# A change to a kernel

A Trainium2 kernel in raw Bass. Each change is traced through the code before it is run; then its result is given, and at the end why.

## The inputs

From the reference program:

~~~python
kernel_name = 'mk_decoder_preln_d2_seqx_r4_165c09'
~~~

The reference program's inputs, by name, type and shape:

~~~text
x: float32 [16, 128, 256]
ctx_1024: float32 [16, 128, 256]
itok_Bx1xSx1_0_63: int32 [16, 1, 128, 1]
mask_BxSxS2_bf0: bool [16, 128, 128]
L0_attn_qk: float32 [256, 256]
L0_attn_ov: float32 [256, 256]
L0_xattn_Wq: float32 [256, 256]
L0_xattn_bq: float32 [256]
L0_xattn_Wk: float32 [256, 256]
L0_xattn_bk: float32 [256]
L0_xattn_Wv: float32 [256, 256]
L0_xattn_bv: float32 [256]
L0_ffn_w_router: float32 [256, 16]
L0_ffn_b_router: float32 [16]
L0_ffn_w1: float32 [1024, 256]
L0_ffn_b1: float32 [1024]
L0_ffn_w2: float32 [256, 1024]
L0_ffn_b2: float32 [256]
L1_attn_w_qkv: float32 [768, 256]
L1_attn_b_qkv: float32 [768]
L1_attn_w_o: float32 [256, 256]
L1_attn_b_o: float32 [256]
L1_xattn_ln_q_w: float32 [256]
L1_xattn_ln_q_b: float32 [256]
L1_xattn_w_q: float32 [256, 256]
L1_xattn_b_q: float32 [256]
L1_xattn_ln_k_w: float32 [256]
L1_xattn_ln_k_b: float32 [256]
L1_xattn_w_k: float32 [256, 256]
L1_xattn_b_k: float32 [256]
L1_xattn_ln_v_w: float32 [256]
L1_xattn_ln_v_b: float32 [256]
L1_xattn_w_v: float32 [256, 256]
L1_xattn_b_v: float32 [256]
L1_xattn_ln_o_w: float32 [256]
L1_xattn_ln_o_b: float32 [256]
L1_xattn_w_o: float32 [256, 256]
L1_xattn_b_o: float32 [256]
L1_ffn_gate_weight: float32 [8, 256]
L1_ffn_w_gate: float32 [8, 128, 256]
L1_ffn_w_up: float32 [8, 128, 256]
L1_ffn_w_down: float32 [8, 256, 128]
L1_ffn_ws_gate: float32 [256, 256]
L1_ffn_ws_up: float32 [256, 256]
L1_ffn_ws_down: float32 [256, 256]
~~~

## The kernel

This version passes the check below. Parts that the changes do not touch are left out, as marked.

~~~python
from contextlib import ExitStack
import numpy as np
import concourse.bass as bass
from concourse import mybir
P = 128
F32 = mybir.dt.float32
BF16 = mybir.dt.bfloat16
F16 = mybir.dt.float16
U8 = mybir.dt.uint8
I32 = mybir.dt.int32
ALU = mybir.AluOpType
ACT = mybir.ActivationFunctionType
AX = mybir.AxisListType
B, S, D = 16, 128, 256
C = D // P
H, DH = 16, 16
PAIRS = B // 2
# ... lines 18 to 34 left out
for _name, _n in (("bq0", C), ("bk0", C), ("b1", FF), ("bq1", C), ("bk1", C), ("gq", C), ("gk", C),
                  ("gv", C), ("go", C), ("even", 1), ("odd", 1), ("place", B), ("lane", 1)):
    VEC[_name] = (sum(n for _, n in VEC.values()), _n)
NVEC = sum(n for _, n in VEC.values())
ROWS = {}
for _name, _n in (("bv0", D), ("br", NB), ("b2", D), ("bv1", D), ("bo1", D), ("bxq", D), ("bxk", D),
                  ("bxv", D), ("bxo", D), ("cosq", DH), ("sinq", DH), ("cosk", DH), ("sink", DH), ("region", E), ("steps", REGION // P),
                  ("upto", E * E), ("tile", TILES), ("tile128", TILES)):
    ROWS[_name] = (sum(n for _, n in ROWS.values()), _n)
NROW = sum(n for _, n in ROWS.values())
def program(nc, x, ctxT, ctx, tokq, tokk, mask, ident, causal, vec, rows, lnb, before, blank,
# ... lines 46 to 48 left out
    with stack:
# ... lines 50 to 53 left out
        X = sb("X", [P, B, D])
# ... lines 55 to 146 left out
        sgt = [pT0[1][:, r, :] for r in two]
        yt = [pr[r][:].rearrange("p a s -> p (a s)")[:, 0:D] for r in range(4)]
        flat = [t[:].rearrange("p a s -> p (a s)") for t in pT]
        flat += [va[r // 2][:, r % 2].rearrange("p h d -> p (h d)") for r in range(4)]
        flat += [hT[r // 4][:].rearrange("p a b -> p (a b)")[:, (r % 4) * 2 * D:(r % 4 + 1) * 2 * D] for r in range(8)]
        routed = [t.rearrange("p (k d) -> p k d", k=2) for t in flat]
        lg = sb("lg", [P, 2, NB])
        lmx = sb("lmx", [P, 2])
        lsh = sb("lsh", [P, 2, NB])
        le = sb("le", [P, 2, NB + 8 - TOPB])
        ls = sb("ls", [P, 2, E + 8 - TOPE])
        tops5 = sb("tops5", [P, 2, 8])
        kept5 = sb("kept5", [P, 2, E + 8 - TOPE])
        top = sb("top", [P, 2, 8])
        tops = sb("tops", [P, 2, 8])
        kept = sb("kept", [P, 2, NB + 8 - TOPB])
        nm = sb("nm", [P, 2, P])
        nmT = [mask4[:].rearrange("p b s -> p (b s)").bitcast(F32)[:, r * T:(r + 1) * T] for r in two]
        keep = [[t[:].rearrange("p a s -> p (a s)").rearrange("p (c t) -> p c t", t=T) for t in ring] for ring in (pr, pT)]
        sg = [t[:].rearrange("p j s -> p (j s)") for t in sh]
        hm = [t[:].rearrange("p b s -> p (b s)").bitcast(F32)[:, r * T:(r + 1) * T] for t in (mb0, mb1) for r in range(4)]
        diag = Wx[:].rearrange("p i c d -> p (i c d)")
        diag = [diag[:, i * P:(i + 1) * P] for i in range(2 * TOPE * (PAIRS - AHEAD))]
        bst5 = sb("bst5", [P, 2, 6])
        mv5 = [sb(f"mv5{r}", [P, 2, 2]) for r in two]
        ve5, rstd5 = sb("ve5", [P, 2]), [sb(f"rstd5{r}", [P, 2]) for r in two]
        eg, eg1 = sb("eg", [P, 2, E]), sb("eg1", [P, 2, E])
        best = sb("best", [P, B, 8])
        den, dene, deni = sb("den", [P, B]), sb("dene", [P, B]), sb("deni", [P, B])
        share, comb = sb("share", [P, B, TOPE]), sb("comb", [P, B, TOPE])
        picked = [sb(f"picked{r}", [P, 2, E], BF16) for r in two]
        picked_sum = sb("picked_sum", [P, E], BF16)
        counted = sb("counted", [P, PAIRS + 1, E], BF16)
        strict = sb("strict", [P, P])
        spots, first = sb("spots", [P, 2, E]), sb("first", [P, 2, E])
        both, one = sb("both", [P, 2]), sb("one", [P, 2])
        slot_of = sb("slot_of", [P, PAIRS, 2, TOPE], I32)
        cnt, reach = sb("cnt", [P, E]), sb("reach", [P, E])
        flat = pr[0][:].rearrange("p a s -> p (a s)")
        over_step = flat[:, 0:E * (REGION // P)].rearrange("p (e m) -> p e m", e=E)
        over_upto = flat[:, E * (REGION // P):E * (REGION // P) + E * E].rearrange("p (a e) -> p a e", a=E)
        flat = [t[:].rearrange("p a s -> p (a s)")[:, 0:TILES * (E - 1)].rearrange("p (t e) -> p t e", e=E - 1) for t in pr[1:3]]
        behind, tiles_behind = flat
        many = sb("many", [P, E])
        flat = mask4[:].rearrange("p b s -> p (b s)")
        who_at, row_at, ids = (flat[:, i * TILES:(i + 1) * TILES] for i in range(3))
        who, gone, base, row, lane_row = (flat[:, i * TILES:(i + 1) * TILES].bitcast(F32) for i in range(3, 8))
        zero = sb("zero", [P, 1])
        def sems(names):
            return [sem(n) for n in names.split()]
        s_x0, s_x1, s_x2, s_x3, s_const, s_mask, s_out = sems("s_x0 s_x1 s_x2 s_x3 s_const s_mask s_out")
        s_still, s_ov = sems("s_still s_ov")
        s_ct, s_cx = sems("s_ct0 s_ct1"), sems("s_cx0 s_cx1")
        s_w = [sem(f"s_w{f}") for f in range(6)]
        s_small, s_zero, s_ones, s_bf, s_eq, s_mb, s_folded = sems("s_small s_zero s_ones s_bf s_eq s_mb s_folded")
        st_done, mv_done, ve_done, rstd_done, xn_done = sems("st_done mv_done ve_done rstd_done xn_done")
        xadd, xmid, heads_added = sems("xadd xmid heads_added")
        mx0_done, nmx0_done, sm0_done, ri0_done = sems("mx0_done nmx0_done sm0_done ri0_done")
        mx_done, ri_done, kM_done, masked_done = sems("mx_done ri_done kM_done masked_done")
        cst_done, cmv_done, cve_done, crs_done = sems("cst_done cmv_done cve_done crs_done")
        rc_done, rk_done, rq_done = sems("rc_done rk_done rq_done")
        hst_done, hmv_done, hve_done, hrs_done = sems("hst_done hmv_done hve_done hrs_done")
        lmx_done, lsh_done, le_done, top_done, tops_done, kept_done, nm_done = sems(
            "lmx_done lsh_done le_done top_done tops_done kept_done nm_done")
        st5_done, mv5_done, ve5_done, rstd5_done, xn5_done, eg1_done, ls_done = sems(
            "st5_done mv5_done ve5_done rstd5_done xn5_done eg1_done ls_done")
        top5_done, tops5_done, kept5_done, picked_done, counted_done = sems(
            "top5_done tops5_done kept5_done picked_done counted_done")
        spots_done, first_done, one_done, slot_done = sems("spots_done first_done one_done slot_done")
        den_done, dene_done, deni_done, share_done, comb_done = sems(
            "den_done dene_done deni_done share_done comb_done")
        cnt_done, step_done, many_done, upto_done, reach_done, behind_done, who_done, base_done, row_done, tab_done = sems(
            "cnt_done step_done many_done upto_done reach_done behind_done who_done base_done row_done tab_done")
        s_counts, s_wgu, s_blank, s_init, ids_done, sgt_done, diag_done = sems("s_counts s_wgu s_blank s_init ids_done sgt_done diag_done")
        half_added, added = ([sem(f"{n}{p}") for p in range(AHEAD)] for n in ("half_added", "added"))
        s_scatter = [sem(f"s_scatter{r}") for r in range(4)]
        s_xt = [sem(f"s_xt{r}") for r in range(6)]
        s_yt = [sem(f"s_yt{r}") for r in range(4)]
        s_routed = [sem(f"s_routed{p}") for p in range(PAIRS)]
        s_kept, kept_hidden = sems("s_kept kept_hidden")
# ... lines 227 to 233 stand in the diff
        ATT = {1: 0, 3: 1, 4: 2}
        def stage(U):
            return U // PAIRS if 0 <= U < UNITS else None
        def whole(W):
            return 0 <= W < 5 * PAIRS
        def late(U, lag):
            return U - lag if 0 <= U - lag < PAIRS else None
        def attends(U):
            return stage(U) in ATT
# ... lines 243 to 248 stand in the diff
        def normed(W):
            return W + 1 if W < 4 * PAIRS else W + 1 - PAIRS
        def earlier(U, j):
            return (U, 0) if j else (U - 1, 1)
        turns = dict.fromkeys(RINGS, 0)
        spot = {}
        def begin(ring, *what):
            k, names = turns[ring], RINGS[ring]
            turns[ring] = k + 1
            spot[what] = names[k % len(names)], k // len(names) + 1
            return spot[what]
        def full(*what):
            b, n = spot[what]
            return filled[b], n
        def emptied(*what):
            b, n = spot[what]
            return drained[b], n
        def xp(p):
            return X[:, 2 * p:2 * p + 2, :]
        def xs(p, j):
            return X[:, 2 * p + j, :]
        def over(ap, n):
            return ap.unsqueeze(1).to_broadcast([P, n, ap.shape[1]])
        def along(ap, n):
            return ap.unsqueeze(2).to_broadcast([P, ap.shape[1], n])
        def four(b):
            return bank[b][:, :].rearrange("p (a s) -> p a s", a=4)
        def twice(b):
            return bank[b][:, :].rearrange("p (j d) -> p j d", j=2)
        def by_head(ap):
            return ap.rearrange("p j (h d) -> p (j h) d", d=DH)
        @block.tensor
        def _(pe):
            mm, tr = nc.tensor.matmul, nc.tensor.transpose
            def turn_pair(b, src):
                for c in range(C):
                    for j in two:
                        o = c * T + j * S
                        last = tr(bank[b][:, o:o + S], src[:, j, c * P:(c + 1) * P], idn[:])
                last.then_inc(filled[b], 1)
            def across(b, w, moving, col=0):
                for o in range(C):
                    for c in range(C):
                        last = mm(bank[b][:, o * T:(o + 1) * T], w[:, c, col + o * P:col + (o + 1) * P],
                                  moving[:, c, :], start=c == 0, stop=c == C - 1)
                last.then_inc(filled[b], 1)
            def along_tokens(b, still, w, n=D, col=0):
                for j in two:
                    for c in range(C):
                        last = mm(bank[b][:, j * n:(j + 1) * n], still[:, c, j * S:(j + 1) * S],
                                  w[:, c, col:col + n], start=c == 0, stop=c == C - 1)
                last.then_inc(filled[b], 1)
            def turn_x(W):
                b, n = begin("pj", "xT", W)
                pe.wait_ge(drained[b], n - 1)
                if stage(W) == 4:
                    pe.wait_ge(*emptied("o", W - PAIRS))
                    turn_pair(b, xp(W % PAIRS))
                else:
                    pe.wait_ge(xn_done, normed(W))
                    turn_pair(b, xn[W % 4])
            def query0(W):
                b, n = begin("pj", "q", W)
                pe.wait_ge(drained[b], n - 1)
                pe.wait_ge(*emptied("xT", W))
                across(b, Wqk, xnT[W % 3])
            def scores0(U):
                b, n = begin("sc", "s0", U)
                pe.wait_ge(drained[b], n - 1)
                pe.wait_ge(*emptied("q", U))
                for j in two:
                    s = slice(j * S, (j + 1) * S)
                    for c in range(C):
                        last = mm(bank[b][:, s], qT[U % 2][:, c, s], xnT[U % 3][:, c, s],
                                  start=c == 0, stop=c == C - 1)
                last.then_inc(filled[b], 1)
            def turn_probs0(U):
                b, n = begin("pj", "p0", U)
                pe.wait_ge(drained[b], n - 1)
                pe.wait_ge(sm0_done, U + 1)
# ... lines 329 to 346 left out
            def scores(U, j):
# ... lines 348 to 353 left out
                for n in range(4 * j, 4 * j + 4):
                    b, k = begin("sc", "s", U, n)
                    pe.wait_ge(drained[b], k - 1)
                    added = masks is not None and n not in DVE_MASKED[masking(U)]
# ... lines 358 to 596 left out
            def half(U, j):
                Z, k = earlier(U, j)
                f = stage(U)
                if f in ATT:
# ... lines 601 to 614 left out
                if f in ATT:
# ... lines 616 to 767 left out
            shared_up(4, 0)
            shared_up(4, 1)
            shared_down(3)
            shared_down(4)
            pe.wait_ge(tab_done, 3)
            pe.wait_ge(s_wgu, 16)
            at = {}
            for t in range(-2, TILES + 2):
                if 0 <= t < TILES:
                    expert_up(t, at[t])
                if 0 <= t + 1 < TILES:
                    at[t + 1] = pe.value_load(who_at[0:1, t + 1:t + 2], min_val=0, max_val=(E - 1) * D)
                if t + 2 < TILES:
                    turn_tile(t + 2)
                if t >= TILES:
                    shared_up(AHEAD, 0, (t - TILES,))
                if 0 <= t - 2:
                    expert_down(t - 2, at[t - 2])
                if 0 <= t - 1 < TILES:
                    turn_hidden(t - 1)
            for p in range(AHEAD, PAIRS):
                for e in range(SH):
                    if (p, e) != (AHEAD, 0):
                        shared_up(p, e)
            for p in range(AHEAD, PAIRS):
                shared_down(p)
            for p in range(AHEAD, PAIRS):
                routed_down(p)
        @block.vector
        def _(dve):
            v = nc.vector
            def stats(src, b, s_b, n):
                for j in two:
                    last = v.bn_stats(b[:, j, :], src(j))
                last.then_inc(s_b, 1)
                dve.wait_ge(s_b, n + 1)
            def averages(m, b, s_m):
                for j in two:
                    last = v.bn_aggr(m[:, j, :], b[:, j, :])
                last.then_inc(s_m, 1)
            def normalise(dst, src, m, s, done):
                for j in two:
                    last = v.tensor_scalar(dst[:, j, :], src(j), m[:, j, 0:1], s[:, j:j + 1],
                                           ALU.subtract, ALU.mult)
                last.then_inc(done, 1)
            def x_stats(W):
                f, p = W // PAIRS, W % PAIRS
                if f == 0:
                    dve.wait_ge((s_x0, s_x1, s_x2, s_x3)[min(p, 3)], 16)
                elif f == 2:
                    dve.wait_ge(heads_added, p + 1)
                else:
                    dve.wait_ge(*emptied({1: "o0", 3: "y2", 4: "o", 5: "o"}[f], W - PAIRS))
                stats(lambda j: xs(p, j), bst[W % 2], st_done, W)
                averages(mv[W % 2], bst[W % 2], mv_done)
            def x_norm(W):
                p = W % PAIRS
                dve.wait_ge(rstd_done, W + 1)
                normalise(xn[W % 4], lambda j: xs(p, j), mv[W % 2], rstd[W % 2], xn_done)
            def softmax0(U):
                r = U % 2
                b, n = spot["s0", U]
                if U == 0:
                    dve.wait_ge(s_const, 48)
                dve.wait_ge(filled[b], n)
                v.tensor_tensor(sh[r][:], bank[b][:, 0:T].rearrange("p (j s) -> p j s", j=2),
                                over(caus[:], 2), ALU.add).then_inc(drained[b], 1)
                dve.wait_ge(drained[b], n)
                v.tensor_reduce(mx0[r][:], sh[r][:], AX.X, ALU.max).then_inc(mx0_done, 1)
                dve.wait_ge(mx0_done, U + 1)
                v.tensor_scalar(nmx[r][:], mx0[r][:], -1.0 / 16.0, None, ALU.mult).then_inc(nmx0_done, 1)
            def inverse_sums0(U):
                dve.wait_ge(sm0_done, U + 1)
                v.reciprocal(rin0[U % 2][:], rsum[U % 2][:]).then_inc(ri0_done, 1)
            def residual0(U):
                b, n = spot["o0", U]
                dve.wait_ge(ri0_done, U + 1)
                dve.wait_ge(filled[b], n)
                for j in two:
                    last = v.scalar_tensor_tensor(xs(U, j), bank[b][:, j * D:(j + 1) * D],
# ... lines 848 to 856 stand in the diff
                dve.wait_ge(filled[b], k)
                side = {1: mb0, 4: mb1}[f][:, 2 * p + n // 4, :]
                v.tensor_tensor(four(b), four(b), over(side, 4), ALU.add).then_inc(masked_done, 1)
            def maxima(U, n):
                b, k = spot["s", U, n]
                dve.wait_ge(filled[b], k)
                if n in DVE_MASKED[masking(U)]:
                    dve.wait_ge(masked_done, masked(U, n))
                v.tensor_reduce(mx[n % 4][:], four(b), AX.X, ALU.max, negate=True).then_inc(mx_done, 1)
            def copy_probs(U, n):
                if n in ACT_TURNS[stage(U)]:
                    return
                b, k = spot["pT", U, n]
                dve.wait_ge(filled[b], k)
                v.tensor_copy(pT[n % 4][:], four(b)).then_inc(drained[b], 1)
            def norm_heads(U, j):
                b, k = spot["OT", U, j]
                src = bank[b][:, :].rearrange("p (h d) -> p h d", h=H)
                dve.wait_ge(filled[b], k)
                v.reciprocal(rin[j][:], src[:, :, DH:DH + 1].rearrange("p h o -> p (h o)")).then_inc(ri_done, 1)
                if U // PAIRS == 1:
                    dve.wait_ge(heads_added, max(U % PAIRS - 1, 0))
                dve.wait_ge(ri_done, 2 * att(U) + j + 1)
                v.tensor_tensor(hd[U % 2][:, j, :].rearrange("p (h d) -> p h d", h=H), src[:, :, 0:DH],
                                along(rin[j][:], DH), ALU.mult).then_inc(drained[b], 1)
            def values(W):
                b, k = spot["v", W]
                src = bank[b][:, :].rearrange("p (j h d) -> p j h d", j=2, h=H)
                dst = va[W % 2][:, :, :, 0:DH]
                dve.wait_ge(filled[b], k)
                if W // PAIRS == 4:
                    dve.wait_ge(crs_done, W % PAIRS + 1)
                    bias = bias4[:, 2, :].rearrange("p (h d) -> p h d", h=H)
                    for j in two:
                        last = v.scalar_tensor_tensor(dst[:, j], src[:, j], crs[W % PAIRS][:, j:j + 1], bias,
                                                      ALU.mult, ALU.add)
                    last.then_inc(drained[b], 1)
                else:
                    bias = R({1: "bv0", 3: "bv1"}[W // PAIRS]).rearrange("p (h d) -> p h d", h=H)
                    v.tensor_tensor(dst, src, bias.unsqueeze(1).to_broadcast([P, 2, H, DH]),
                                    ALU.add).then_inc(drained[b], 1)
            def queries(W, i):
                b, n = spot["q", W]
                dve.wait_ge(filled[b], n)
                for o in range(C):
                    last = v.tensor_scalar(qT[W % 2][:, o, :], bank[b][:, o * T:(o + 1) * T], (0.25, 0.0625)[i],
                                           bq[i][:, o:o + 1], ALU.mult, ALU.add)
                last.then_inc(drained[b], 1)
            def residual(what, U):
                f, p = U // PAIRS, U % PAIRS
                b, n = spot[what, U]
                dve.wait_ge(filled[b], n)
                dve.wait_ge(xadd, PAIRS * (f - 2) + p + 1)
                if f == 4:
                    dve.wait_ge(hrs_done, p + 1)
                    for j in two:
                        last = v.scalar_tensor_tensor(xs(p, j), bank[b][:, j * D:(j + 1) * D], hrs[p % 2][:, j:j + 1],
                                                      xs(p, j), ALU.mult, ALU.add)
                    last.then_inc(drained[b], 1)
                else:
                    v.tensor_tensor(xp(p), twice(b), xp(p), ALU.add).then_inc(drained[b], 1)
            def router_logits(W):
                b, n = spot["r", W]
                p = W % PAIRS
                dve.wait_ge(filled[b], n)
                v.tensor_tensor(lg[:], bank[b][:, 0:2 * NB].rearrange("p (j e) -> p j e", j=2),
                                over(R("br"), 2), ALU.add).then_inc(drained[b], 1)
                dve.wait_ge(drained[b], n)
                v.tensor_reduce(lmx[:], lg[:], AX.X, ALU.max).then_inc(lmx_done, 1)
                dve.wait_ge(lmx_done, p + 1)
                v.tensor_tensor(lsh[:], lg[:], along(lmx[:], NB), ALU.subtract).then_inc(lsh_done, 1)
            def router_choice(W):
                p = W % PAIRS
                dve.wait_ge(le_done, p + 1)
                for j in two:
                    last = v.max(top[:, j, :], le[:, j, :])
                last.then_inc(top_done, 1)
                dve.wait_ge(top_done, p + 1)
                v.tensor_copy(tops[:, :, 0:TOPB], top[:, :, 0:TOPB]).then_inc(tops_done, 1)
                dve.wait_ge(tops_done, p + 1)
# ... lines 937 to 1111 left out
            def half(U, j):
                f = stage(U)
                Z, k = earlier(U, j)
                if f in ATT:
                    for n in range(4 * j, 4 * j + 4):
                        if n not in DVE_MASKED[masking(U)]:
# ... lines 1118 to 1124 left out
                    for n in range(4 * j, 4 * j + 4):
                        if n in DVE_MASKED[masking(U)]:
                            add_mask(U, n)
                    for n in range(4 * j, 4 * j + 4):
                        if n in DVE_MASKED[masking(U)]:
# ... lines 1130 to 1142 left out
                if f in ATT and not (j == 1 and f == 1 and stage(U + 1) == 1):
# ... lines 1144 to 1324 left out
        def _(act):
# ... lines 1326 to 1391 left out
            def half(U, j):
                Z, k = earlier(U, j)
                f = stage(U)
                if f in ATT:
# ... lines 1396 to 1402 left out
                if f in ATT:
# ... lines 1404 to 1409 left out
                if f in ATT:
# ... lines 1411 to 1819 left out
        before=np.triu(np.ones((P, P), one), 1), blank=blank,
# ... lines 1821 to 1841 left out
~~~

## The check

Each version is built for the chip and then run in the instruction-level simulator with its race detector on. The run must end, and the outputs must be finite and agree with the reference within bounds. A version can fail by a data race, a semaphore race, a deadlock, NaN or inf, wrong values, a read of memory that it has not written, or a refusal by the build. The simulator fills memory that was never written with NaN and refuses most reads of bytes that still belong to an earlier tile.

## Change 1, to the kernel above

~~~diff
--- before.py
+++ after.py
@@ -227,7 +227,7 @@
         s_keep = [sem(f"s_keep{r}") for r in two]
         sg_done = sem("sg_done")
         ACT_TURNS = {1: (2, 6), 3: (2, 6), 4: (1, 2, 5, 6)}
-        DVE_MASKED = {1: (2, 3, 6, 7), 3: (), 4: (3, 7), 5: ()}
+        DVE_MASKED = {1: (2, 3, 6, 7), 3: (), 4: (3, 7), 5: (), 6: (2, 3, 6, 7)}
         FOLD = 2 * PAIRS + 2
         block = stack.enter_context(nc.Block())
         UNITS = 5 * PAIRS + 1
@@ -243,6 +243,8 @@
         def overtaken(U, j):
             return stage(U) in (1, 3, 4) and (U % PAIRS, j) != (PAIRS - 1, 1)
         def masking(U):
+            if 4 * PAIRS <= U < 4 * PAIRS + 3:
+                return 6
             return 5 if U >= 4 * PAIRS + 6 else stage(U)
         def att(U):
             return PAIRS * ATT[U // PAIRS] + U % PAIRS
@@ -848,9 +850,8 @@
                                                   rin0[U % 2][:, j:j + 1], xs(U, j), ALU.mult, ALU.add)
                 last.then_inc(drained[b], 1)
             def masked(U, n):
-                f, p = U // PAIRS, U % PAIRS
-                here = DVE_MASKED[masking(U)]
-                return (f == 4) * PAIRS * len(DVE_MASKED[1]) + p * len(here) + sum(m <= n for m in here)
+                past = sum(len(DVE_MASKED[masking(W)]) for W in range(PAIRS, U) if stage(W) in ATT)
+                return past + sum(m <= n for m in DVE_MASKED[masking(U)])
             def add_mask(U, n):
                 f, p = U // PAIRS, U % PAIRS
                 b, k = spot["s", U, n]
~~~

### Trace

1. Hunk one adds key 6 with heads (2, 3, 6, 7) to `DVE_MASKED`. Hunk two makes `masking(U)` return 6 for U in 32, 33, 34 (4*PAIRS = 32, PAIRS = 8); U >= 38 still returns 5. Hunk three replaces the closed form in `masked` by a running sum over units W from 8 to U-1 with `stage(W) in ATT`. Touched: semaphore `masked_done`, the score banks of ring "sc", mask tile `mb1`, and the tensor-engine choice `added = masks is not None and n not in DVE_MASKED[masking(U)]`.

2. Old counts. Stage 1 covers U = 8..15, four DVE heads each, 32 in all. Stage 3 covers 24..31 with none. Stage 4 covers 32..39: units 32..37 have two each, 38 and 39 have none. Old value at U=32, n=3: 1*8*4 + 0 + 1 = 33. At U=37, n=7: 32 + 10 + 2 = 44.

3. New counts. U=8, n=2: past 0, value 1; n=7 gives 4. U=15, n=7: 28 + 4 = 32. U=32: past = 32 plus 0 for 24..31, so n=2,3,6,7 give 33..36. U=33 gives 37..40, U=34 gives 41..44. U=35, n=3: past = 44, value 45; n=7: 46. U=37, n=7: 50. Stage 2 units 16..23 are skipped because 2 is not in `ATT`, so `DVE_MASKED[2]` is never looked up. UNITS = 41 makes stage(40) = 5, outside `ATT`.

4. Does the increment stream match? `add_mask` increments `masked_done` by 1 per head under the same test `n in DVE_MASKED[masking(U)]`, in ascending n within each half. Half 0 adds 2 and 3, half 1 adds 6 and 7, on one DVE queue in order. The wait in `maxima` names exactly the ordinal of its own head, so a wait can be met only once that head's add has finished. `ACT`'s queue has unprinted lines that may use the count, but `masked` is local to the vector block.

5. Are new heads legal for `add_mask`? `side = {1: mb0, 4: mb1}[f][:, 2 * p + n // 4, :]` uses f = 4 for U = 32..34, so `mb1` rows 2p + 0 or 1. The same rows were already read for n = 3 and 7 at these units, so heads 2 and 6 read no new mask bytes. The operands are one PSUM bank and one SBUF row, written back to PSUM in fp32, within the rule that one tensor input may come from PSUM.

6. Does `hm`, which aliases `mb0` and `mb1`, get written before these reads? `hm` is `[... for t in (mb0, mb1) for r in range(4)]`. Its writers and their waits are left out. Reads of row 2p + n//4 by the DVE were already present at units 32..37, up to row 11; the new reads end at row 5 in the same halves as head 3 or 7. Any ordering by the later DVE reads covers the earlier new ones.

7. PE side: `added` turns false for n = 2, 6 at units 32..34, so the identity-mask matmul is dropped there. The score matmul must then carry the start flag; lines 358 on are left out, but the same two-way branch serves n = 3, 7 and stage 1 heads 2, 6. `masks` for stage 4 is in use for heads 0, 1, 4, 5, so any wait there still has users.

8. DVE/PE/ACT ordering on the score bank: `add_mask` waits `filled[b]`, writes the bank, then `maxima` waits `masked_done` and reads. ACT's exponent follows `mx_done`, which follows that maximum. Heads 2 and 6 gain the same chain as stage 1 has.

9. Is there a deadlock through the half's order? In `half`, unmasked heads go first: 0, 1, then adds for 2, 3, then maxima 2, 3. At stage 4 before, the order was 0, 1, 2, then 3; the maximum order is unchanged at 0, 1, 2, 3, so `mx_done` ordinals hold. The adds wait for `filled` of heads 2 and 3 before maximum 2; with the ring of score banks, head 3's bank must not need head 2's drain. Stage 1 runs the identical pattern. The printed lines do not show ring "sc", but `RINGS` is fixed across stages. What lies between these loops at 1118 to 1124 is unseen.

10. Do other lines key on `masking(U)` with 6? The printed uses index `DVE_MASKED`, which has 6. `ACT_TURNS` is indexed by `stage(U)`, so no missing key arises there.

11. Weighing: the riskiest new access is DVE's in-place add on heads 2 and 6 of units 32..34, closed by `dve.wait_ge(masked_done, masked(U, n))` with exact ordinals 33..50. The remaining doubt is the hidden PE and half lines. The forecast is a pass.

Verdict before the run: it passes the check (chance of passing: 85 in 100).

### Result

The version passed the check.

## Why change 1 passed

A near version failed with a data race:

~~~text
RaceCondition: Single-core race (core 0)
READ(sc3) without proper synchronization with prior op WRITE(sc3) which is DVE instruction #884, but this READ is only synchronized with DVE instructions through #875.
Prior Instruction I-8430 : DVE TensorTensor wait:S[filled_sc3]>=57 out=[dt.float32@sc3_set:[[512, 128], [1, 512]]] in=[dt.float32@sc3_set:[[512, 128], [1, 512]], dt.bfloat16@mb1_set+768:[[2048, 128], [0, 4], [1, 128]]] op=AluOpType.add  update:S[masked_done]++1
[cut]
~~~

From that version to this one:

~~~diff
--- before.py
+++ after.py
@@ -851,7 +851,6 @@
                 last.then_inc(drained[b], 1)
             def masked(U, n):
-                f, p = U // PAIRS, U % PAIRS
-                here = DVE_MASKED[masking(U)]
-                return (f == 4) * PAIRS * len(DVE_MASKED[1]) + p * len(here) + sum(m <= n for m in here)
+                past = sum(len(DVE_MASKED[masking(W)]) for W in range(PAIRS, U) if stage(W) in ATT)
+                return past + sum(m <= n for m in DVE_MASKED[masking(U)])
             def add_mask(U, n):
                 f, p = U // PAIRS, U % PAIRS
~~~

Units 32..34 now give the DVE four heads each, while units 35..37 keep two. The risk is the count that `maxima` waits for, and it shows after the denser units, at 35 and later.

The new sum walks the units: `past = sum(len(DVE_MASKED[masking(W)]) for W in range(PAIRS, U) if stage(W) in ATT)`. At U=35, n=3 it gives 32 + 12 + 1 = 45, the true ordinal of that add.

The near version kept `p * len(here)`, which assumes that every earlier unit of the stage had as many heads as this one. At U=35, n=3 it gives 32 + 3*2 + 1 = 39, a count already met by unit 33's head 6. At U=37, n=7 it gives 44 where 50 are due. At units 32..34 both forms agree (33..44).

The message fits. The prior write, DVE instruction #884, reads `mb1_set+768`; at 128 elements a row that is row 6 = `2 * p + n // 4`, so p=3, U=35, and n=3 is the only DVE-masked head that uses that row (head 7 uses row 7). The READ is synchronized only through #875. The reader is likely the `tensor_reduce` in `maxima`; the message does not name it.

The deciding rule comes from the code and the message: the READ must be synchronized with DVE instructions through the producing add, here by a wait on `masked_done` that counts that add. The Trainium skill's VectorE page adds that same-engine order does not make a read after a write safe.

On a chip. No chip run of this version is shown, and a pass in the simulator leaves that open.

The trace in hindsight. The forecast was right. Steps 3 and 4 decided it: 33..44 for units 32..34, then 45, 46 at unit 35 and 50 at U=37, n=7, each equal to its add's ordinal.

Step 11 is false in placing "exact ordinals 33..50" on "heads 2 and 6 of units 32..34": those units hold 33..44, heads 2 and 6 take 33, 35, 37, 39, 41, 43, and 45..50 belong to units 35..37. The old count was right at 32..34 and first wrong at 35, so the riskiest wait was misplaced.

Steps 6, 7, 8 and 9 leaned on left-out lines: the `hm` writers, the matmul branch, ACT's chain and the "sc" ring. The pass settles these doubts for the simulator only.

To carry over. When a change makes the number of semaphore increments per unit uneven within a stage, recount every closed-form wait that multiplies by the current unit's number, above all at the first unit after the change of density.
